# A change to a kernel

A Trainium2 kernel in Tile for eight cores. Each change is traced through the code before it is run; then its result is given, and at the end why.

## The inputs

From the reference program:

~~~python
kernel_name = 'mk_adaln_d1_jaxref_r8_40161d'
_drawn_inputs = setup_float32
def setup_float32(seed: int=0):
    np.random.seed(seed)
    _w = jnp.asarray
    def _L0_attn_setup():
        import jax, jax.numpy as jnp
        import numpy as np
        B, L, E, H = (4, 128, 128, 16)
        D = E // H
        SPARSITY = 0.4
        NEG_INF = jnp.float32(-1e+30)
        key = jax.random.key(0)
        ks = jax.random.split(key, 8)
        s = 0.02
        return {'hidden_states': jax.random.normal(ks[0], (B, L, E), jnp.float32), 'qkv_w': jax.random.normal(ks[1], (3 * E, E), jnp.float32) * s, 'qkv_b': jax.random.normal(ks[2], (3 * E,), jnp.float32) * s, 'r_w1': jax.random.normal(ks[3], (E // 4, E), jnp.float32) * s, 'r_b1': jax.random.normal(ks[4], (E // 4,), jnp.float32) * s, 'r_w2': jax.random.normal(ks[5], (H, E // 4), jnp.float32) * s, 'r_b2': jax.random.normal(ks[6], (H,), jnp.float32) * s}
    _L0_attn_in = _L0_attn_setup()
    def _L0_ffn_setup():
        import jax, jax.numpy as jnp
        import numpy as np
        B, T, D, E = (4, 128, 128, 8)
        HD = 4 * D
        key = jax.random.key(0)
        k1, k2, k3, k4 = jax.random.split(key, 4)
        std = 0.5 * D ** (-0.5)
        bound = 3.0 ** 0.5 * std
        x = jax.random.normal(k1, (B, T, D), dtype=jnp.float32)
        router_w = jax.random.normal(k2, (E, D), dtype=jnp.float32) * 0.02
        expert_fc = jax.random.uniform(k3, (E, D, HD), dtype=jnp.float32, minval=-bound, maxval=bound)
        expert_proj = jax.random.normal(k4, (E, D, HD), dtype=jnp.float32) * 0.02
        return {'x': x, 'router_w': router_w, 'expert_fc': expert_fc, 'expert_proj': expert_proj}
    _L0_ffn_in = _L0_ffn_setup()
    _L0_c = _w((lambda *s: np.random.randn(*s).astype(np.float32) * 0.05)(1, 128))
    _L0_wmod = _w((lambda *s: np.random.randn(*s).astype(np.float32) * 0.05)(128, 6 * 128) * 128 ** (-0.5))
    _d = {'L0_attn_hidden_states': _L0_attn_in['hidden_states'], 'L0_attn_qkv_w': _L0_attn_in['qkv_w'], 'L0_attn_qkv_b': _L0_attn_in['qkv_b'], 'L0_attn_r_w1': _L0_attn_in['r_w1'], 'L0_attn_r_b1': _L0_attn_in['r_b1'], 'L0_attn_r_w2': _L0_attn_in['r_w2'], 'L0_attn_r_b2': _L0_attn_in['r_b2'], 'L0_ffn_router_w': _L0_ffn_in['router_w'], 'L0_ffn_expert_fc': _L0_ffn_in['expert_fc'], 'L0_ffn_expert_proj': _L0_ffn_in['expert_proj'], 'L0_c': _L0_c, 'L0_wmod': _L0_wmod}
    _x0 = _d['L0_attn_hidden_states']
    _d['L0_attn_hidden_states'] = jax.random.normal(jax.random.fold_in(jax.random.key(0), 1), (1, 2048, 128), dtype=_x0.dtype)
    del _x0
    return _d
def setup_float32(seed=0):
    import zlib
    import numpy as np
    out = dict(_drawn_inputs(seed))
    spreads = {}
    factors = {'L0_attn_qkv_w': 8.0,
     'L0_attn_qkv_b': 8.0,
     'L0_attn_r_w1': 8.0,
     'L0_attn_r_b1': 8.0,
     'L0_attn_r_w2': 8.0}
    for name, (base, spread) in spreads.items():
        noise = np.random.default_rng([zlib.crc32(name.encode()), seed]).standard_normal(out[name].shape)
        drawn = base * np.exp(spread * noise) if base else spread * noise
        out[name] = jnp.asarray(drawn.astype(out[name].dtype))
    for name, factor in factors.items():
        out[name] = (out[name] * factor).astype(out[name].dtype)
    return out
def setup_inputs():
    return {k: jnp.asarray(v).astype(jnp.bfloat16) for k, v in setup_float32(0).items()}
~~~

## The kernel

This version passes the check below. Parts that the changes do not touch are left out, as marked.

~~~python
from concourse import bass, mybir
from concourse.kernels.custom_comms.mesh import (
    tile_mesh_allgather_device,
    tile_mesh_alltoall_device,
)
FP = mybir.dt.float32
BF = mybir.dt.bfloat16
I32 = mybir.dt.int32
U32 = mybir.dt.uint32
OP = mybir.AluOpType
AF = mybir.ActivationFunctionType
AX = mybir.AxisListType
GROUPS = [list(range(8))]
K_KEEP = 819
SL = 126
NCH = 13
LIM = 70.0
NBIG = 32
UNIT = 33.0 / (1 << 22)
STEPS = [UNIT * 4096, UNIT * 64, UNIT]
N_ACT = 1088
N_DVE = 2048 - N_ACT
def input_shard_spec():
    c8 = ("core_a", "core_b", "hbm")
    return {"L0_attn_r_w2": (c8, None), "L0_attn_r_b2": (c8,)}
def kernel(tc, ins, outs):
    nc = tc.nc
    V, A, G, T, SP = nc.vector, nc.scalar, nc.gpsimd, nc.tensor, nc.sync
    x_d = ins["L0_attn_hidden_states"]
    out_d = outs[0]
    with tc.sbuf_pool(name="sb", bufs=1) as sb:
        def st(shape, dt, name):
            return sb.tile(shape, dt, name=name, tag=name)
# ... lines 34 to 40 left out
        A.dma_start(out=ccol[:], in_=ins["L0_c"].rearrange("o d -> d o"), )
# ... lines 42 to 49 left out
        b1 = st([32, 1], BF, "b1")
# ... lines 51 to 70 left out
        ms.__enter__()
        ident = st([128, 128], BF, "ident")
        V.tensor_scalar(ident[:], col[:], pidx[:], None, op0=OP.is_equal)
        tri = st([128, 128], BF, "tri")
        V.tensor_scalar(tri[:], col[:], pidx[:], None, op0=OP.is_gt)
        idx64 = st([128, 1], FP, "idx64")
        V.tensor_scalar(idx64[:], pidx[:], 64.0, -64.0, op0=OP.is_ge, op1=OP.mult)
# ... lines 78 to 85 left out
        with nc.allow_low_precision("0/1 selection matrix"):
            V.tensor_reduce(
                rsel[:],
                ident[:].rearrange("p (g r) -> p r g", g=4)[:, 0:18, :],
                axis=AX.X,
                op=OP.add,
# ... lines 92 to 112 left out
        b2h = st([128, 3], FP, "b2h")
        G.tensor_scalar(b2h[:, 0:2], b2[:], 0.5, None, op0=OP.mult)
        G.tensor_copy(b2h[0:64, 2:3], b2h[0:64, 0:1])
        G.tensor_copy(b2h[64:128, 2:3], b2h[64:128, 1:2])
# ... lines 117 to 124 left out
        cidx = st([128, 2, 7, 16], BF, "cidx")
        G.iota(cidx[:], pattern=[[0, 2], [1, 7], [0, 16]], base=0, channel_multiplier=0, allow_small_or_imprecise_dtypes=True)
        hoff = st([128, 2, 16], FP, "hoff")
        for h in range(2):
            G.memset(hoff[:, h, :], (0.5 + 63.0 * h) / SL - 0.5)
        iota_s = st([128, 2, SL, 4], BF, "iota_s")
        for h in range(2):
            G.iota(iota_s[:, h], pattern=[[1, SL], [0, 4]], base=-63 * h, channel_multiplier=0, allow_small_or_imprecise_dtypes=True)
        kbuf = st([SL, NCH, 4, 32], BF, "kbuf")
        G.memset(kbuf[:], 0.0)
        vbuf = st([SL, NCH, 32], BF, "vbuf")
        G.memset(vbuf[:], 0.0)
        zq = st([128, 16, 4, 32], BF, "zq")
        G.memset(zq[:], 0.0)
        mfb = st([128, 16, 2], FP, "mfb")
        G.memset(mfb[:], 0.0)
        iota8 = st([128, 8], FP, "iota8")
        G.iota(iota8[:], pattern=[[1, 8]], base=0, channel_multiplier=0, allow_small_or_imprecise_dtypes=True)
        epst = st([128, 1], FP, "epst")
        G.memset(epst[:], 1e-5)
        flag = st([1, 1], I32, "flag")
        h1 = st([32, 2048], BF, "h1")
        xn = st([128, 16, 128], BF, "xn")
        hT = st([128, 2048], BF, "hT")
        qT = st([128, 2048], BF, "qT")
        qT2 = [st([128, 2048], BF, f"qT2{h}") for h in range(2)]
        s_key = st([128, 2048], FP, "s_key")
        s_tok = st([128, 2, 16], FP, "s_tok")
        mod = st([128, 6], FP, "mod")
        gab = st([128, 256], FP, "gab")
        kT = st([128, NCH * SL], BF, "kT")
        pjT = st([128, 8, 4, 128], BF, "pjT")
        rwT = st([128, 8], BF, "rwT")
        wkq = st([128, 48], BF, "wkq")
        thr4 = st([128, 2, 2], FP, "thr4")
        with tc.psum_pool(name="psf", bufs=1) as pf:
            def ps(shape, dt, name, tag, bufs=1):
                return pf.tile(shape, dt, name=name, tag=tag, bufs=2 if tag in ("a", "t") else 1)
            pd = ps([128, 512], FP, "pd", "w")
            def warm(n, src):
                for _ in range(n):
                    T.matmul(pd[:, 0 : src.shape[-1]], lhsT=ident[:], rhs=src, start=True, stop=True)
            th = st([128, 1], FP, "th")
            A.activation(th[:], ccol[:], AF.Tanh, scale=0.5)
            stats = st([128, 16, 6], FP, "stats")
            for t in range(4):
                V.bn_stats(stats[:, t, :], x_sb[:, t, :])
            for t in range(4, 16):
# ... lines 173 to 180 left out
            V.tensor_scalar(dif[:], dif[:], 0.25, 1e-5, op0=OP.mult, op1=OP.add)
            V.tensor_scalar(mean[:], mean[:], 0.5, None, op0=OP.mult)
            V.scalar_tensor_tensor(var[:], var[:], 1.0 / 128, dif[:], op0=OP.mult, op1=OP.add)
            sd = st([128, 16], FP, "sd")
# ... lines 185 to 195 left out
            def norm(t):
                if t % 8 in (1, 3, 6):
                    A.activation(xn[:, t, :], x_sb[:, t, :], AF.Identity, bias=nmr[:, t : t + 1], scale=rstd[:, t : t + 1])
                else:
                    V.tensor_scalar(xn[:, t, :], x_sb[:, t, :], mean[:, t : t + 1], rstd[:, t : t + 1], op0=OP.subtract, op1=OP.mult)
            pw1 = ps([128, 88], BF, "pw1", "a")
            T.transpose(pw1[:, 0:32], w1row[:], ident[0:32, 0:32])
            T.transpose(pw1[:, 32:80], wrow[:], ident[0:48, 0:48])
            T.transpose(pw1[:, 80:88], rwrow[:], ident[0:8, 0:8])
            pm = ps([128, 64], FP, "pm", "a")
            for k in (0, 1, 3, 4):
                for u in range(2):
                    T.matmul(pm[:, k : k + 1], lhsT=wmod[:, 128 * k : 128 * k + 128], rhs=schl[:, u : u + 1], start=u == 0, stop=u == 1)
            T.matmul(pm[:, 8:9], lhsT=bq_rep[:].rearrange("p a b -> p (a b)"), rhs=onerow[:, 0:1], start=True, stop=True)
            T.matmul(pm[:, 9:41], lhsT=onerow[:], rhs=bkv_row[:].rearrange("p a b c -> p (a b c)"), start=True, stop=True)
            T.matmul(pm[:, 41:57], lhsT=onerow[:], rhs=brow[:, 0:16], start=True, stop=True)
            for t in range(8):
                norm(t)
            w1T = st([128, 32], BF, "w1T")
            V.tensor_copy(w1T[:], pw1[:, 0:32])
            V.tensor_copy(wkq[:, 0:32].rearrange("p (h v d) -> p h v d", h=2, v=2), pw1[:, 48:80].rearrange("p (v h d) -> p h v d", v=2, h=2))
            V.tensor_copy(wkq[:, 32:48], pw1[:, 32:48])
            V.tensor_copy(wq_rep[:, :, 0:16], pw1[:, 32:48].unsqueeze(1).broadcast_to([128, 4, 16]))
            for k in (0, 3):
                V.tensor_copy(mod[:, k : k + 1], pm[:, k : k + 1])
                V.tensor_scalar(mod[:, k + 1 : k + 2], pm[:, k + 1 : k + 2], 1.0, None, op0=OP.add)
            bias = st([128, 49], FP, "bias")
            V.tensor_copy(bias[:], pm[:, 8:57])
            V.tensor_copy(rwT[:], pw1[:, 80:88])
            pkv = ps([128, 2, 512], FP, "pkv", "kv")
            pzt = ps([128, 16, 2], FP, "pzt", "zt")
            pts = {}
            phs = {}
            def tr(j):
                pts[j] = ps([128, 512], BF, "pt", "t")
                for i in range(4):
                    T.transpose(pts[j][:, 128 * i : 128 * i + 128], xn[:, 4 * j + i, :], ident[:])
            def ht(j):
                cs = slice(512 * j, 512 * j + 512)
                V.tensor_scalar(hT[:, cs], pts[j][:], mod[:, 1:2], mod[:, 0:1], op0=OP.mult, op1=OP.add)
            def hid(j):
                cs = slice(512 * j, 512 * j + 512)
                phs[j] = ps([32, 512], FP, "ph", "a")
                T.matmul(phs[j][:], lhsT=w1T[:], rhs=hT[:, cs], start=True, stop=True)
                if j % 2 == 0:
                    V.tensor_scalar(h1[:, cs], phs[j][:], b1[:], 0.0, op0=OP.add, op1=OP.max)
                else:
                    A.activation(h1[:, cs], phs[j][:], AF.Relu, bias=b1[:])
            def kq(j):
                for t in range(4 * j, 4 * j + 4):
                    T.matmul(pkv[:, t // 8, 48 * (t % 8) : 48 * (t % 8) + 48], lhsT=hT[:, 128 * t : 128 * t + 128], rhs=wkq[:], start=True, stop=True)
            def key(j):
                cs = slice(512 * j, 512 * j + 512)
                pz = ps([128, 512], FP, "pz", "a")
                T.matmul(pz[:], lhsT=w2rep[:].rearrange("p a b -> p (a b)"), rhs=h1[:, cs], start=True, stop=True)
                A.activation(s_key[:, cs], pz[:], AF.Tanh, scale=0.5, bias=b2h[:, 2:3])
            def ktok(j):
                for i in range(4):
                    t = 4 * j + i
                    T.matmul(pzt[:, t, :], lhsT=h1[:, 128 * t : 128 * t + 128], rhs=w2T[:], start=True, stop=True)
            def kvev(g):
                pv = pkv[:, g, 0:384].rearrange("p (t c) -> p t c", c=48)
                V.tensor_tensor(
                    kvr[:, :, 0:16, 8 * g : 8 * g + 8],
                    pv[:, :, 0:32].rearrange("p t (h c) -> p h c t", h=2),
                    bias[:, 1:33].rearrange("p (h c) -> p h c", h=2).unsqueeze(3).broadcast_to([128, 2, 16, 8]),
                    op=OP.add,
                )
                V.tensor_tensor(qtk[:, 8 * g : 8 * g + 8, :], pv[:, :, 32:48], bias[:, 33:49].unsqueeze(1).broadcast_to([128, 8, 16]), op=OP.add)
            qtk = st([128, 16, 16], BF, "qtk")
            warm(6, x_sb[:, 12:16, :].rearrange("p a b -> p (a b)"))
            tr(0)
            tr(1)
# ... lines 269 to 308 left out
            big = st([128, 2, 16], BF, "big")
            pqm = ps([2, 128], BF, "pqm", "t")
            pqb = ps([128, 2], FP, "pqb", "t")
            def side0():
                V.tensor_tensor(sqq[:].rearrange("p t h d -> p t (h d)"), qtk[:], qtk[:], op=OP.mult)
            def side1():
                V.tensor_reduce(qn[:], sqq[:], axis=AX.X, op=OP.add)
            def side2():
                V.tensor_reduce(qm[:], qn[:].rearrange("p t h -> p h t"), axis=AX.X, op=OP.max)
                T.transpose(pqm[:], qm[:], ident[:])
            def side3():
                V.tensor_tensor(sqk[:], kvr[:, :, 0:8, :], kvr[:, :, 0:8, :], op=OP.mult)
                V.tensor_reduce(qx[:], pqm[:], axis=AX.X, op=OP.max)
                V.tensor_scalar(qd[:], ident[0:2, 0:2], qx[:], None, op0=OP.mult)
                T.matmul(pqb[:], lhsT=ones[0:2, 2, :], rhs=qd[:], start=True, stop=True)
            def side4():
                V.tensor_reduce(kn[:], sqk[:].rearrange("p h d t -> p h t d"), axis=AX.X, op=OP.add)
            def side5():
                V.tensor_copy(qmax[:], pqb[:])
                for h in range(2):
                    V.tensor_scalar(big[:, h, :], kn[:, h, :], qmax[:, h : h + 1], 8.0 * LIM * LIM, op0=OP.mult, op1=OP.is_gt)
            sides = [side0, side1, side2, side3, side4, side5]
            acc0 = ps([128, 1], FP, "acc0", "a")
            acc1 = ps([128, 1], FP, "acc1", "kv")
            accB = ps([128, 2], FP, "accB", "zt")
            accs = [acc0, acc1]
            thr = offs[:, 0:1]
            for q in range(3):
                jv = st([128, N_DVE], BF, f"jv{q}")
                ja = st([128, N_ACT], BF, f"ja{q}")
                cv = st([128, 1], FP, f"cv{q}")
                ca = st([128, 1], FP, f"ca{q}")
                V.tensor_scalar(jv[:], s_key[:, 0:N_DVE], thr, None, op0=OP.is_ge, op1=OP.add, accum_out=cv[:])
                A.activation(ja[:], s_key[:, N_DVE:2048], AF.Sign, bias=thr, scale=-1.0, accum_out=ca[:])
                sides[2 * q]()
                c2 = st([128, 1], FP, f"c2{q}")
                if q == 0:
                    for h in range(2):
                        A.activation(s_tok[:, h, :], pzt[:, :, h], AF.Tanh, scale=0.5, bias=b2h[:, h : h + 1])
                V.scalar_tensor_tensor(c2[:], ca[:], -0.5, cv[:], op0=OP.mult, op1=OP.add)
                mk = st([128, 3], BF, f"mk{q}")
                V.tensor_scalar(mk[:], kc[:], c2[:], None, op0=OP.is_le)
                if q < 2:
                    T.matmul(accs[q][:], lhsT=blk[:, q, :], rhs=mk[:, 2:3], start=q == 0, stop=True)
                if q == 0:
                    T.matmul(acc1[:], lhsT=blk[:, q, :], rhs=mk[:, 2:3], start=True, stop=False)
                T.matmul(accB[:], lhsT=ones[:, q, :], rhs=mk[:, 0:2], start=q == 0, stop=q == 2)
                sides[2 * q + 1]()
                if q < 2:
                    nthr = st([128, 1], FP, f"thr{q}")
                    V.scalar_tensor_tensor(nthr[:], accs[q][:], UNIT, offs[:, q + 1 : q + 2], op0=OP.mult, op1=OP.add)
                    thr = nthr[:]
                warm(5, jv[:, 0:512])
            def queries(g):
                pq = ps([128, 2, 512], FP, "pq", "kv")
                for k in range(2):
                    c0 = 1024 * g + 512 * k
                    T.matmul(pq[:, k, :], lhsT=wq_rep[:].rearrange("p a b -> p (a b)"), rhs=hT[:, c0 : c0 + 512], start=True, stop=True)
                A.activation(qT[:, 1024 * g : 1024 * g + 1024], pq[:].rearrange("p a b -> p (a b)"), AF.Identity, bias=bias[:, 0:1])
            V.tensor_scalar(thr4[:, 0, :], accB[:], UNIT, lo_c + STEPS[2], op0=OP.mult, op1=OP.add)
            V.tensor_scalar(thr4[:, 1, :], accB[:], UNIT, lo_c, op0=OP.mult, op1=OP.add)
            m = st([128, 3, 2, 16], BF, "m")
            V.tensor_tensor(m[:, 1], s_tok[:], thr4[:, 0, :].unsqueeze(2).broadcast_to([128, 2, 16]), op=OP.is_ge)
# ... lines 372 to 382 left out
            queries(0)
            pp = ps([128, 6, 16], FP, "pp", "a")
            T.matmul(pp[:], lhsT=tri[:], rhs=inc[:, :, 15:16].broadcast_to([128, 6, 16]), start=True, stop=False)
            T.matmul(pp[:], lhsT=ident[:], rhs=inc[:], start=False, stop=False)
            T.matmul(pp[:, 4:6, :], lhsT=ones[:, 2, :], rhs=inc[:, 2:4, 15:16].broadcast_to([128, 2, 16]), start=False, stop=False)
            T.matmul(pp[:, 2:6, :].rearrange("p (a h) t -> p a h t", a=2), lhsT=ones[:, 2, :], rhs=inc[:, 0:2, 15:16].broadcast_to([128, 2, 16]).unsqueeze(1).broadcast_to([128, 2, 2, 16]), start=False, stop=True)
            tb = st([128, 2, 16], BF, "tb")
            V.tensor_tensor(tb[:], big[:], m[:, 2], op=OP.mult)
# ... lines 391 to 393 left out
            V.scalar_tensor_tensor(nf[:], nt[:], 64.0, inc[:, 0:2, 15], op0=OP.mult, op1=OP.add)
            pf2 = ps([1, 2], FP, "pf2", "a")
            T.matmul(pf2[:], lhsT=ones[:, 2, 0:1], rhs=nf[:], start=True, stop=True)
            queries(1)
            ppf = pp[:].rearrange("p a t -> p (a t)")
            m2 = st([128, 3, 2, 16], FP, "m2")
            V.scalar_tensor_tensor(m2[:].rearrange("p k h t -> p (k h t)"), ppf, float(K_KEEP), m[:].rearrange("p k h t -> p (k h t)"), op0=OP.is_le, op1=OP.mult)
            BIG = 2048.0
# ... lines 402 to 406 left out
            chf = st([128, 2, 16], FP, "chf")
            V.scalar_tensor_tensor(chf[:], pos[:], 1.0 / SL, hoff[:], op0=OP.mult, op1=OP.add)
            M23 = float(3 << 22)
            V.tensor_scalar(chf[:], chf[:], M23, -M23, op0=OP.add, op1=OP.add)
            slot = st([128, 2, 16], BF, "slot")
            V.scalar_tensor_tensor(slot[:], chf[:], -float(SL), pos[:], op0=OP.mult, op1=OP.add)
            chb = st([128, 2, 16], BF, "chb")
            V.tensor_copy(chb[:], chf[:])
            fl = st([1, 1], FP, "fl")
            warm(10, jv[:, 0:512])
            oh = st([128, 2, 7, 16], BF, "oh")
            S = [st([128, 4, SL, 4], BF, f"S{h}") for h in range(2)]
            X = [st([128, 4, 119, 4], BF, f"X{h}") for h in range(2)]
            def onehot(h, u):
                ts = slice(8 * u, 8 * u + 8)
                gs = slice(2 * u, 2 * u + 2)
                V.tensor_tensor(
                    S[h][:, gs],
                    iota_s[:, h, :, 0:4].unsqueeze(1).broadcast_to([128, 2, SL, 4]),
                    slot[:, h, ts].rearrange("p (g r) -> p g r", r=4).unsqueeze(2).broadcast_to([128, 2, SL, 4]),
                    op=OP.is_equal,
                )
                if h == 0 and u == 0:
                    V.tensor_tensor(oh[:], cidx[:], chb[:].unsqueeze(2).broadcast_to([128, 2, 7, 16]), op=OP.is_equal)
                for g in range(2 * u, 2 * u + 2):
                    V.tensor_tensor(
                        X[h][:, g].rearrange("p (c k) r -> p c k r", c=7),
                        kvr[:, h, :, 4 * g : 4 * g + 4].unsqueeze(1).broadcast_to([128, 7, 17, 4]),
                        oh[:, h, :, 4 * g : 4 * g + 4].unsqueeze(2).broadcast_to([128, 7, 17, 4]),
                        op=OP.mult,
                    )
            def compact(h, u, px):
                for t in range(8 * u, 8 * u + 8):
                    T.matmul(px[:].rearrange("p a b -> p (a b)"), lhsT=S[h][:, t // 4, :, t % 4], rhs=X[h][:, t // 4, :, t % 4], start=t == 0, stop=t == 15)
            def fill(h, px):
                c0 = 6 * h
                V.tensor_scalar(kbuf[:, c0 : c0 + 7, :, 8 * h : 8 * h + 8], px[:, :, 0:8].unsqueeze(2).broadcast_to([SL, 7, 4, 8]), 1.0 / 8.0**0.5, None, op0=OP.mult)
                V.tensor_scalar(kbuf[:, c0 : c0 + 7, :, 16 + h], px[:, :, 16:17].broadcast_to([SL, 7, 4]), -1.0, None, op0=OP.mult)
                if h == 0:
                    A.copy(vbuf[:, c0 : c0 + 7, 9 * h : 9 * h + 9], px[:, :, 8:17])
                else:
                    V.tensor_copy(vbuf[:, c0 : c0 + 7, 9 * h : 9 * h + 9], px[:, :, 8:17])
            def kt(c0, n, pool, tag, eng):
                pk = pool.tile([128, 4, SL], FP, name="pk", tag=tag, bufs=2 if tag == "a" else 1)
                for k in range(n):
                    T.matmul(pk[:, k, :], lhsT=kbuf[:, c0 + k].rearrange("p a b -> p (a b)"), rhs=ident[0:SL, 0:SL], start=True, stop=True)
                kTv = kT[:, c0 * SL : (c0 + n) * SL]
                pkv2 = pk[:, 0:n, :].rearrange("p a b -> p (a b)")
                if eng is V:
                    V.tensor_copy(kTv, pkv2)
                else:
                    A.copy(kTv, pkv2)
            px0 = ps([SL, 7, 17], FP, "px", "t")
            onehot(0, 0)
            compact(0, 0, px0)
            warm(3, jv[:, 0:512])
            onehot(0, 1)
            compact(0, 1, px0)
            warm(4, jv[:, 0:512])
            V.tensor_reduce(fl[:], pf2[:], axis=AX.X, op=OP.max)
            V.tensor_scalar(flag[:], fl[:], float(NBIG) + 0.5, None, op0=OP.is_gt)
            fill(0, px0)
            kt(0, 4, pf, "a", A)
            kt(4, 2, pf, "a", V)
            warm(4, jv[:, 0:512])
        snd = st([18, 8, 256], BF, "snd")
        rcv = st([18, 8, 256], BF, "rcv")
        with tc.psum_pool(name="psa", bufs=1, reuse_waits="tile") as pa:
            rv = nc.values_load(flag[0:1, 0:1], engines=[mybir.EngineType.PE, mybir.EngineType.DVE], min_val=0, max_val=1, skip_runtime_bounds_check_because="the value is the result of a comparison, 0 or 1")
            def true_max(h):
                with tc.If(rv > 0):
                    for t in range(16):
                        part = sb.tile([128, 2], FP, name="part", tag="part", bufs=2)
                        for k in range(2):
                            pmx = pa.tile([128, 512], FP, name="pmx", tag="x", bufs=1)
                            T.matmul(pmx[:, 0:410], lhsT=qT[0:32, 128 * t : 128 * t + 128], rhs=kT[0:32, 819 * h + 409 * k : 819 * h + 409 * k + 410], start=True, stop=True)
                            V.tensor_reduce(part[:, k : k + 1], pmx[:, 0:410], axis=AX.X, op=OP.max)
                        V.tensor_tensor(mfb[:, t, h : h + 1], part[:, 0:1], part[:, 1:2], op=OP.max)
            def shift_a(h, j):
                pm1 = pa.tile([128, 4, NBIG], FP, name="pm1", tag="x", bufs=1)
                for i in range(4):
                    t = 4 * j + i
                    T.matmul(pm1[:, i], lhsT=qT[0:32, 128 * t : 128 * t + 128], rhs=kT[0:32, 819 * h : 819 * h + NBIG], start=True, stop=True)
                mxt = sb.tile([128, 4], FP, name="mxt", tag="mxt", bufs=2)
                V.tensor_reduce(mxt[:], pm1[:], axis=AX.X, op=OP.max)
                V.tensor_tensor(
                    zq[:, 4 * j : 4 * j + 4, :, 16 + h],
                    mxt[:].unsqueeze(2).broadcast_to([128, 4, 4]),
                    mfb[:, 4 * j : 4 * j + 4, h : h + 1].broadcast_to([128, 4, 4]),
                    op=OP.max,
                )
            def shift_b(h, j):
                pq2 = pa.tile([128, 512], FP, name="pq2", tag="x", bufs=1)
                cs = slice(512 * j, 512 * j + 512)
                for i in range(4):
                    t = 4 * j + i
                    T.matmul(pq2[:, 128 * i : 128 * i + 128], lhsT=zq[:, t].rearrange("p a b -> p (a b)"), rhs=ident[:], start=True, stop=True)
                V.tensor_tensor(qT2[h][:, cs], pq2[:], qT[:, cs], op=OP.add)
            def gates():
                scb = st([128, 2, 128], BF, "scb")
                V.tensor_copy(scb[:], schl[:].unsqueeze(2).broadcast_to([128, 2, 128]))
                pg = pa.tile([128, 256], FP, name="pg", tag="x", bufs=1)
                for k, mm in enumerate((2, 5)):
                    for u in range(2):
                        T.matmul(pg[:, 128 * k : 128 * k + 128], lhsT=scb[:, u, :], rhs=wmod[:, 128 * mm : 128 * mm + 128], start=u == 0, stop=u == 1)
                gsg = st([128, 256], FP, "gsg")
                V.tensor_scalar(gsg[:], pg[:], 0.0, 2.0, op0=OP.is_ge, op1=OP.mult)
                gng = st([128, 256], FP, "gng")
                V.tensor_scalar(gng[:], pg[:], -1.0, 0.25, op0=OP.mult, op1=OP.max)
                V.tensor_tensor(gab[:], pg[:], gng[:], op=OP.max)
                V.scalar_tensor_tensor(gab[:], gsg[:], -1.0, gab[:], op0=OP.add, op1=OP.mult)
            def scores(g):
                pst = pa.tile([SL, 3, 512], FP, name="pst", tag="s", bufs=2)
                for k, (j, c) in enumerate(g):
                    r = 32 * (c % 4)
                    T.matmul(pst[:, k, :], lhsT=kT[r : r + 32, SL * c : SL * c + SL], rhs=qT2[c // 6 if c < 12 else 1][r : r + 32, 512 * j : 512 * j + 512], start=True, stop=True)
                pT = sb.tile([SL, 3, 512], BF, name="pT", tag="pT", bufs=4)
                n = len(g)
                A.activation(pT[:, 0:n, :], pst[:, 0:n, :], AF.Exp)
                return pT
            def proj_t(e):
                pp2 = pa.tile([128, 4, 128], BF, name="pp2", tag="x", bufs=1)
                for j in range(4):
                    T.transpose(pp2[:, j, :], pj_sb[:, e, 128 * j : 128 * j + 128], ident[:])
                V.tensor_copy(pjT[:, e], pp2[:])
            po = {}
            oT = {}
            def values(g, pT):
                for k, (j, c) in enumerate(g):
                    h = 0 if c < 6 else 1
                    if c in (0, 6):
                        po[h, j] = pa.tile([128, 512], FP, name="po", tag="o", bufs=1)
                    r = 32 * (c % 4)
                    T.matmul(po[h, j][r : r + 32, :], lhsT=vbuf[:, c, :], rhs=pT[:, k, :], start=c - 6 * h < 4, stop=c >= (2 if h == 0 else 9))
                    if c in (5, 12):
                        oT[h, j] = st([128, 512], BF, f"oT{h}{j}")
                        V.tensor_copy(oT[h, j][:], po[h, j][:])
            def fold(j):
                pc = pa.tile([18, 512], FP, name="pc", tag="x", bufs=1)
                T.matmul(pc[:], lhsT=rsel[:], rhs=oT[0, j][:], start=True, stop=False)
                T.matmul(pc[:], lhsT=rsel[:], rhs=oT[1, j][:], start=False, stop=True)
                V.tensor_copy(snd[:, 2 * j : 2 * j + 2, :], pc[:].rearrange("p (a b) -> p a b", a=2))
            groups = []
            for j in range(4):
                groups += [[(j, c) for c in r] for r in ((0, 1, 2), (3, 4, 5))]
            for j in range(4):
                groups += [[(j, c) for c in r] for r in ((6, 7, 8), (9, 10), (11, 12))]
            px1 = []
            def b0():
                onehot(1, 0)
                px1.append(pa.tile([SL, 7, 17], FP, name="px", tag="x", bufs=1))
                compact(1, 0, px1[0])
            def b1():
                onehot(1, 1)
                compact(1, 1, px1[0])
                fill(1, px1[0])
            extra = {
                0: [b0],
                1: [b1],
                2: [lambda: shift_a(0, 2), lambda: shift_b(0, 2)],
                3: [lambda: kt(6, 4, pa, "x", V)],
                4: [lambda: shift_a(0, 3), lambda: shift_b(0, 3)],
                5: [lambda: kt(10, 3, pa, "x", V), lambda: true_max(1)],
                6: [lambda: shift_a(1, 0), lambda: shift_b(1, 0)],
                7: [lambda: shift_a(1, 1), lambda: shift_b(1, 1)],
                8: [gates],
                9: [lambda: proj_t(0)],
                10: [lambda: shift_a(1, 2)],
                11: [lambda: shift_b(1, 2)],
                12: [lambda: fold(0), lambda: proj_t(1)],
                13: [lambda: shift_a(1, 3)],
                14: [lambda: shift_b(1, 3), lambda: proj_t(2)],
                15: [lambda: fold(1), lambda: proj_t(3)],
                16: [lambda: proj_t(4), lambda: proj_t(5)],
                17: [lambda: proj_t(6), lambda: proj_t(7)],
                18: [lambda: fold(2)],
            }
            true_max(0)
            shift_a(0, 0)
            shift_b(0, 0)
            pend = [(groups[0], scores(groups[0]))]
            shift_a(0, 1)
            shift_b(0, 1)
            for gi in range(len(groups)):
                if gi + 1 < len(groups):
                    g = groups[gi + 1]
                    pend.append((g, scores(g)))
                values(*pend.pop(0))
                for f in extra.get(gi, ()):
                    f()
            fold(3)
        tile_mesh_alltoall_device(tc, rcv[:], snd[:], "R p S c -> S p R c", replica_groups=GROUPS)
        with tc.psum_pool(name="pse", bufs=1) as pe:
            def ps2(shape, dt, name, tag, bufs):
                return pe.tile(shape, dt, name=name, tag=tag, bufs=bufs)
            pat = ps2([128, 2, 8, 18], FP, "pat", "a", 2)
            for u in range(2):
                for R in range(8):
                    T.matmul(pat[:, u, R, :], lhsT=rcv[:, R, 128 * u : 128 * u + 128], rhs=ident[0:18, 0:18], start=True, stop=True)
            patv = pat[:].rearrange("p u r (h k) -> p (u r h) k", h=2)
            rs = st([128, 32], FP, "rs")
            V.reciprocal(rs[:], patv[:, :, 8])
            x2 = st([128, 2, 128], FP, "x2")
            V.tensor_tensor(x2[:].rearrange("p u (g k) -> p (u g) k", k=8), patv[:, :, 0:8], rs[:].unsqueeze(2).broadcast_to([128, 32, 8]), op=OP.mult)
# ... lines 611 to 626 left out
            for u in range(2):
                T.transpose(ph2[:, u, :], xn2[:, u, :], ident[:])
            V.tensor_scalar(h2T[:], ph2[:], mod[:, 4:5], mod[:, 3:4], op0=OP.mult, op1=OP.add)
            plg = ps2([128, 2, 8], FP, "plg", "a", 2)
            for u in range(2):
                T.matmul(plg[:, u, :], lhsT=h2T[:, u, :], rhs=rwT[:], start=True, stop=True)
            lg = st([128, 2, 8], FP, "lg")
            V.tensor_copy(lg[:], plg[:])
# ... lines 635 to 642 left out
            for u in range(2):
                V.tensor_scalar(mask[:, u, :], iota8[:], mif[:, u : u + 1], None, op0=OP.is_equal)
            diag = st([128, 2, 8, 128], BF, "diag")
            for u in range(2):
                for e in range(8):
                    V.tensor_scalar(diag[:, u, e, :], ident[:], mask[:, u, e : e + 1], None, op0=OP.mult)
            ph3 = ps2([128, 2, 128], BF, "ph3", "a", 2)
            for u in range(2):
                T.transpose(ph3[:, u, :], h2T[:, u, :], ident[:])
            h2 = st([128, 2, 128], BF, "h2")
            V.tensor_copy(h2[:], ph3[:])
            h2m = st([128, 8, 2, 128], BF, "h2m")
            for u in range(2):
                for k in range(2):
                    pmk = ps2([128, 4, 128], FP, "pmk", "b", 2)
                    T.matmul(pmk[:], lhsT=h2[:, u, :], rhs=diag[:, u, 4 * k : 4 * k + 4, :], start=True, stop=True)
                    if k == 0:
                        V.tensor_copy(h2m[:, 4 * k : 4 * k + 4, u, :], pmk[:])
                    else:
                        A.copy(h2m[:, 4 * k : 4 * k + 4, u, :], pmk[:])
            act = st([128, 4, 256], BF, "act")
            rel = st([128, 4, 256], BF, "rel")
# ... lines 665 to 674 left out
            for u in range(2):
                ysb = st([128, 8, 128], BF, f"ysb{u}")
                for k in range(2):
# ... lines 678 to 680 left out
                    if k == 0:
                        V.tensor_copy(ysb[:, 0:4, :], py[:])
                    else:
                        A.copy(ysb[:, 4:8, :], py[:])
                pz2 = ps2([128, 128], FP, "pz2", "a", 2)
                for e in range(8):
# ... lines 687 to 689 left out
                V.tensor_tensor(res[:, u, :], t1[:], x2[:, u, :], op=OP.add)
        ms.__exit__(None, None, None)
        tile_mesh_allgather_device(tc, every[:], res[:].rearrange("p u d -> p (u d)"), "R p f -> S p R f", replica_groups=GROUPS)
        SP.dma_start(out=out_d[0].rearrange("(p t) d -> p (t d)", t=16), in_=every[:].rearrange("p r f -> p (r f)"))
~~~

## The check

Each version is built for the chip and then run in the instruction-level simulator with its race detector on. The run must end, and the outputs must be finite and agree with the reference within bounds. A version can fail by a data race, a semaphore race, a deadlock, NaN or inf, wrong values, a read of memory that it has not written, or a refusal by the build. The simulator fills memory that was never written with NaN and refuses most reads of bytes that still belong to an earlier tile. Tile gives a tile its slot at its first write; tiles of one tag take their slots in the order in which the code first writes them, while other ready work may be reordered; a deadlock over slots is found when the kernel is built.

## Change 1, to the kernel above

~~~diff
--- before.py
+++ after.py
@@ -157,6 +157,8 @@
         rwT = st([128, 8], BF, "rwT")
         wkq = st([128, 48], BF, "wkq")
         thr4 = st([128, 2, 2], FP, "thr4")
+        psx = tc.psum_pool(name="psx", bufs=1)
+        pxp = psx.__enter__()
         with tc.psum_pool(name="psf", bufs=1) as pf:
             def ps(shape, dt, name, tag, bufs=1):
                 return pf.tile(shape, dt, name=name, tag=tag, bufs=2 if tag in ("a", "t") else 1)
@@ -223,7 +225,7 @@
             V.tensor_copy(bias[:], pm[:, 8:57])
             V.tensor_copy(rwT[:], pw1[:, 80:88])
             pkv = ps([128, 2, 512], FP, "pkv", "kv")
-            pzt = ps([128, 16, 2], FP, "pzt", "zt")
+            pzt = pxp.tile([128, 16, 2], FP, name="pzt", tag="x")
             pts = {}
             phs = {}
             def tr(j):
@@ -330,7 +332,7 @@
             sides = [side0, side1, side2, side3, side4, side5]
             acc0 = ps([128, 1], FP, "acc0", "a")
             acc1 = ps([128, 1], FP, "acc1", "kv")
-            accB = ps([128, 2], FP, "accB", "zt")
+            accB = pxp.tile([128, 2], FP, name="accB", tag="x")
             accs = [acc0, acc1]
             thr = offs[:, 0:1]
             for q in range(3):
@@ -437,7 +439,7 @@
                     )
             def compact(h, u, px):
                 for t in range(8 * u, 8 * u + 8):
-                    T.matmul(px[:].rearrange("p a b -> p (a b)"), lhsT=S[h][:, t // 4, :, t % 4], rhs=X[h][:, t // 4, :, t % 4], start=t == 0, stop=t == 15)
+                    T.matmul(px.rearrange("p a b -> p (a b)"), lhsT=S[h][:, t // 4, :, t % 4], rhs=X[h][:, t // 4, :, t % 4], start=t == 0, stop=t == 15)
             def fill(h, px):
                 c0 = 6 * h
                 V.tensor_scalar(kbuf[:, c0 : c0 + 7, :, 8 * h : 8 * h + 8], px[:, :, 0:8].unsqueeze(2).broadcast_to([SL, 7, 4, 8]), 1.0 / 8.0**0.5, None, op0=OP.mult)
@@ -456,19 +458,22 @@
                     V.tensor_copy(kTv, pkv2)
                 else:
                     A.copy(kTv, pkv2)
-            px0 = ps([SL, 7, 17], FP, "px", "t")
+            px = pxp.tile([SL, 2, 128], FP, name="px", tag="x")
+            pxv = [px[:, h, 0:119].rearrange("p (c k) -> p c k", c=7) for h in range(2)]
             onehot(0, 0)
-            compact(0, 0, px0)
-            warm(3, jv[:, 0:512])
+            compact(0, 0, pxv[0])
+            warm(1, jv[:, 0:512])
             onehot(0, 1)
-            compact(0, 1, px0)
-            warm(4, jv[:, 0:512])
+            compact(0, 1, pxv[0])
+            onehot(1, 0)
             V.tensor_reduce(fl[:], pf2[:], axis=AX.X, op=OP.max)
             V.tensor_scalar(flag[:], fl[:], float(NBIG) + 0.5, None, op0=OP.is_gt)
-            fill(0, px0)
+            fill(0, pxv[0])
             kt(0, 4, pf, "a", A)
-            kt(4, 2, pf, "a", V)
-            warm(4, jv[:, 0:512])
+            kt(4, 2, pf, "a", A)
+            compact(1, 0, pxv[1])
+            warm(2, jv[:, 0:512])
+            onehot(1, 1)
         snd = st([18, 8, 256], BF, "snd")
         rcv = st([18, 8, 256], BF, "rcv")
         with tc.psum_pool(name="psa", bufs=1, reuse_waits="tile") as pa:
@@ -478,12 +483,12 @@
                     for t in range(16):
                         part = sb.tile([128, 2], FP, name="part", tag="part", bufs=2)
                         for k in range(2):
-                            pmx = pa.tile([128, 512], FP, name="pmx", tag="x", bufs=1)
+                            pmx = pxp.tile([128, 512], FP, name="pmx", tag="x")
                             T.matmul(pmx[:, 0:410], lhsT=qT[0:32, 128 * t : 128 * t + 128], rhs=kT[0:32, 819 * h + 409 * k : 819 * h + 409 * k + 410], start=True, stop=True)
                             V.tensor_reduce(part[:, k : k + 1], pmx[:, 0:410], axis=AX.X, op=OP.max)
                         V.tensor_tensor(mfb[:, t, h : h + 1], part[:, 0:1], part[:, 1:2], op=OP.max)
             def shift_a(h, j):
-                pm1 = pa.tile([128, 4, NBIG], FP, name="pm1", tag="x", bufs=1)
+                pm1 = pxp.tile([128, 4, NBIG], FP, name="pm1", tag="x")
                 for i in range(4):
                     t = 4 * j + i
                     T.matmul(pm1[:, i], lhsT=qT[0:32, 128 * t : 128 * t + 128], rhs=kT[0:32, 819 * h : 819 * h + NBIG], start=True, stop=True)
@@ -496,16 +501,23 @@
                     op=OP.max,
                 )
             def shift_b(h, j):
-                pq2 = pa.tile([128, 512], FP, name="pq2", tag="x", bufs=1)
+                pq2 = pxp.tile([128, 512], FP, name="pq2", tag="x")
                 cs = slice(512 * j, 512 * j + 512)
+                T.matmul(pq2[:], lhsT=ident[:], rhs=qT[:, cs], start=True, stop=False)
                 for i in range(4):
                     t = 4 * j + i
-                    T.matmul(pq2[:, 128 * i : 128 * i + 128], lhsT=zq[:, t].rearrange("p a b -> p (a b)"), rhs=ident[:], start=True, stop=True)
-                V.tensor_tensor(qT2[h][:, cs], pq2[:], qT[:, cs], op=OP.add)
+                    T.matmul(pq2[:, 128 * i : 128 * i + 128], lhsT=zq[:, t].rearrange("p a b -> p (a b)"), rhs=ident[:], start=False, stop=i == 3)
+                if (h, j) == (0, 0):
+                    for k in range(4):
+                        T.matmul(dummy[:], lhsT=ident[:], rhs=hT[:, 0:512], start=True, stop=True)
+                    A.copy(qT2[h][:, 0:256], pq2[:, 0:256])
+                    V.tensor_copy(qT2[h][:, 256:512], pq2[:, 256:512])
+                else:
+                    V.tensor_copy(qT2[h][:, cs], pq2[:])
             def gates():
                 scb = st([128, 2, 128], BF, "scb")
                 V.tensor_copy(scb[:], schl[:].unsqueeze(2).broadcast_to([128, 2, 128]))
-                pg = pa.tile([128, 256], FP, name="pg", tag="x", bufs=1)
+                pg = pxp.tile([128, 256], FP, name="pg", tag="x")
                 for k, mm in enumerate((2, 5)):
                     for u in range(2):
                         T.matmul(pg[:, 128 * k : 128 * k + 128], lhsT=scb[:, u, :], rhs=wmod[:, 128 * mm : 128 * mm + 128], start=u == 0, stop=u == 1)
@@ -525,7 +537,7 @@
                 A.activation(pT[:, 0:n, :], pst[:, 0:n, :], AF.Exp)
                 return pT
             def proj_t(e):
-                pp2 = pa.tile([128, 4, 128], BF, name="pp2", tag="x", bufs=1)
+                pp2 = pxp.tile([128, 4, 128], BF, name="pp2", tag="x")
                 for j in range(4):
                     T.transpose(pp2[:, j, :], pj_sb[:, e, 128 * j : 128 * j + 128], ident[:])
                 V.tensor_copy(pjT[:, e], pp2[:])
@@ -542,7 +554,7 @@
                         oT[h, j] = st([128, 512], BF, f"oT{h}{j}")
                         V.tensor_copy(oT[h, j][:], po[h, j][:])
             def fold(j):
-                pc = pa.tile([18, 512], FP, name="pc", tag="x", bufs=1)
+                pc = pxp.tile([18, 512], FP, name="pc", tag="x")
                 T.matmul(pc[:], lhsT=rsel[:], rhs=oT[0, j][:], start=True, stop=False)
                 T.matmul(pc[:], lhsT=rsel[:], rhs=oT[1, j][:], start=False, stop=True)
                 V.tensor_copy(snd[:, 2 * j : 2 * j + 2, :], pc[:].rearrange("p (a b) -> p a b", a=2))
@@ -551,50 +563,55 @@
                 groups += [[(j, c) for c in r] for r in ((0, 1, 2), (3, 4, 5))]
             for j in range(4):
                 groups += [[(j, c) for c in r] for r in ((6, 7, 8), (9, 10), (11, 12))]
-            px1 = []
-            def b0():
-                onehot(1, 0)
-                px1.append(pa.tile([SL, 7, 17], FP, name="px", tag="x", bufs=1))
-                compact(1, 0, px1[0])
-            def b1():
-                onehot(1, 1)
-                compact(1, 1, px1[0])
-                fill(1, px1[0])
-            extra = {
-                0: [b0],
-                1: [b1],
-                2: [lambda: shift_a(0, 2), lambda: shift_b(0, 2)],
-                3: [lambda: kt(6, 4, pa, "x", V)],
-                4: [lambda: shift_a(0, 3), lambda: shift_b(0, 3)],
-                5: [lambda: kt(10, 3, pa, "x", V), lambda: true_max(1)],
-                6: [lambda: shift_a(1, 0), lambda: shift_b(1, 0)],
-                7: [lambda: shift_a(1, 1), lambda: shift_b(1, 1)],
-                8: [gates],
-                9: [lambda: proj_t(0)],
-                10: [lambda: shift_a(1, 2)],
-                11: [lambda: shift_b(1, 2)],
-                12: [lambda: fold(0), lambda: proj_t(1)],
-                13: [lambda: shift_a(1, 3)],
-                14: [lambda: shift_b(1, 3), lambda: proj_t(2)],
-                15: [lambda: fold(1), lambda: proj_t(3)],
-                16: [lambda: proj_t(4), lambda: proj_t(5)],
-                17: [lambda: proj_t(6), lambda: proj_t(7)],
-                18: [lambda: fold(2)],
-            }
+            def kt_b():
+                pk = pa.tile([128, 2, 512], FP, name="pk", tag="s", bufs=2)
+                for k in range(7):
+                    T.matmul(pk[:, k // 4, SL * (k % 4) : SL * (k % 4) + SL], lhsT=kbuf[:, 6 + k].rearrange("p a b -> p (a b)"), rhs=ident[0:SL, 0:SL], start=True, stop=True)
+                for k, n in ((0, 4), (1, 3)):
+                    V.tensor_copy(kT[:, (6 + 4 * k) * SL : (6 + 4 * k + n) * SL], pk[:, k, 0 : n * SL])
+            dummy = pa.tile([128, 512], FP, name="dummy", tag="o", bufs=1)
+            compact(1, 1, pxv[1])
+            fill(1, pxv[1])
             true_max(0)
             shift_a(0, 0)
             shift_b(0, 0)
             pend = [(groups[0], scores(groups[0]))]
+            kt_b()
             shift_a(0, 1)
-            shift_b(0, 1)
+            ex = {
+                0: [lambda: shift_b(0, 1)],
+                1: [lambda: shift_a(0, 2)],
+                2: [lambda: shift_b(0, 2)],
+                3: [lambda: shift_a(0, 3)],
+                4: [lambda: shift_b(0, 3)],
+                5: [lambda: true_max(1), lambda: shift_a(1, 0)],
+                6: [lambda: shift_b(1, 0)],
+                7: [lambda: shift_a(1, 1)],
+                8: [lambda: shift_b(1, 1)],
+                9: [lambda: shift_a(1, 2)],
+                10: [lambda: shift_b(1, 2)],
+                11: [lambda: shift_a(1, 3)],
+                12: [lambda: shift_b(1, 3)],
+                13: [lambda: fold(0)],
+                14: [lambda: proj_t(0)],
+                15: [lambda: fold(1)],
+                16: [lambda: proj_t(1)],
+                17: [lambda: proj_t(2)],
+                18: [lambda: fold(2)],
+                19: [lambda: proj_t(3)],
+            }
             for gi in range(len(groups)):
                 if gi + 1 < len(groups):
                     g = groups[gi + 1]
                     pend.append((g, scores(g)))
+                for f in ex.get(gi, ()):
+                    f()
                 values(*pend.pop(0))
-                for f in extra.get(gi, ()):
-                    f()
             fold(3)
+            for e in range(4, 8):
+                proj_t(e)
+            gates()
+        psx.__exit__(None, None, None)
         tile_mesh_alltoall_device(tc, rcv[:], snd[:], "R p S c -> S p R c", replica_groups=GROUPS)
         with tc.psum_pool(name="pse", bufs=1) as pe:
             def ps2(shape, dt, name, tag, bufs):
~~~

### Trace

1. Hunks in order.
- Pool `psx` (bufs=1) is entered before `psf`; handle `pxp`.
- `pzt` and `accB` move from tag `zt` of `psf` to tag `x` of `psx`.
- `compact` takes an access pattern: `px.rearrange(...)`.
- `px` becomes one [126, 2, 128] tile in `psx`; `pxv[0]` and `pxv[1]` are its halves. `onehot(1, 0)`, `compact(1, 0)` and `onehot(1, 1)` move into the `psf` block; `kt(4, 2)` evacuates on ScalarE.
- `pmx`, `pm1`, `pq2`, `pg`, `pp2`, `pc` move to `pxp`, tag `x`.
- `shift_b` adds qT through the PE; for (0, 0) it also writes `dummy` and splits the evacuation.
- `b0` and `b1` go; `kt_b` uses tag `s`; `ex` replaces `extra` and runs before `values`; four `proj_t` and `gates` run last; `psx` exits.

2. Bank totals. In `psf`: `w` 1, `a` 2, `kv` 2 (4096 bytes), `t` 2, formerly `zt` 1, which makes 8. Now 7, plus `psx` 1, is 8. The largest `x` tile is `[128, 512]` FP, 2048 bytes, one bank. In `psa`: `s` is 3 banks × 2 = 6, `o` 1, formerly `x` 1. Now 7 plus `psx` 1, again 8. `kt_b`'s `pk` is 4096 bytes inside a 6144-byte slot. The `pse` block opens after `psx.__exit__`. Nesting is last-in first-out: `psx` encloses `psf` and `psa`. Space fits.

3. Slot order on tag `x`, one slot. `pzt` is written by `ktok` and last read by the two Tanh activations at q == 0; these precede `T.matmul(accB[:]...)` in the loop body. `accB` is last read by the two `thr4` lines, before `compact(0, 0, pxv[0])`. `px` is last read in `fill(1, pxv[1])`, before `true_max(0)` and `shift_a(0, 0)`. After that each `x` tile is written and evacuated inside one function. Does any earlier tile need an access that the code writes after its successor's first write? None does, so no slot cycle arises.

4. Two accumulation groups share px's bank. Group 0 starts at t = 0 in `compact(0, 0)`, continues in `compact(0, 1)` and stops at t = 15. Group 1's t = 0 comes in `compact(1, 0)`, after that. The Trainium skill's PSUM page states that a starting matmul clears the written-bits of the whole bank in its quadrants but not the data. Could that spoil group 0? Its accumulation is finished, and `fill(0, pxv[0])` only reads data. Could it spoil group 1? Between `compact(1, 0)` and `compact(1, 1)` no other matmul targets that bank: `kt` and `warm` write tags `a` and `w`, and no other `x` tile may take the slot. t = 8..15 therefore add to t = 0..7. `fill(0)` reads on VectorE and ScalarE while the PE might begin `compact(1, 0)` in the same bank; same-bank accesses of two engines within a tensor are serialized by the tracker, and both are one tile. Columns 119..127 of each half are never read.

5. Shapes of the views. `px[:, h, 0:119]` splits into 7 × 17 with strides 17 and 1, so `compact` merges it back to 119 contiguous columns, matching X's 119. `fill` indexes `px[:, :, 0:8]`, `8:17`, `16:17`, legal on the three-dimensional view.

6. Inputs of the moved work. `onehot(1, u)` needs `oh[:, 1]`; `onehot(0, 0)` computed all of `oh`. S[1] and X[1] are separate tiles, so holding them early overwrites nothing. `kbuf` chunk 6 gets head 0's columns from `fill(0)` and head 1's from `fill(1)`, different columns. `kt_b` follows both.

7. `kt_b` by hand. k = 0: bank 0 columns 0..125, chunk 6. k = 3: bank 0 columns 378..503. k = 4: bank 1 columns 0..125, chunk 10. k = 6: columns 252..377, chunk 12. Evacuation: `kT[:, 756:1260]` from 504 columns, and `kT[:, 1260:1638]` from 378 columns; kT has 13·126 = 1638. Each matmul starts and finishes alone, so repeated starts in one bank lose nothing.

8. `true_max(0)` reads kT columns 0..818, of which 756..818 belong to chunk 6. Who writes them first? In the printed lines `kt_b` follows it, so these columns are unwritten there. The read stands inside `with tc.If(rv > 0)`, taken only when `pf2` exceeds NBIG. In the version before, `kt(6, 4, ...)` also came at extra 3, after `true_max(0)`, and the inputs and the flag's arithmetic do not change. Since that version passes, either the branch is not taken on these inputs or the columns are filled by lines left out. Neither depends on this diff, so the suspicion adds nothing new. `true_max(1)` at 5 follows `kt_b`.

9. `shift_b` arithmetic. `T.matmul(pq2[:], lhsT=ident[:], rhs=qT[:, cs], start=True, stop=False)` writes 512 columns and sets their bits; four matmuls with start=False add zq's transpose to 128 columns each. The bits are set, so they accumulate, giving qT + zqᵀ in fp32, rounded once to bf16 as before. Only the last quarter carries stop=True. Does that matter? The PSUM page says the last-matmul flag has no observable effect, and `pp` already ends with a stop on a part of its columns and is read whole. For (0, 0), ScalarE and VectorE read disjoint columns of one bank, which would collide if concurrent; both read one tile, so the tracker serializes them.

10. `dummy`: tag `o`, slot taken at its first write in `shift_b(0, 0)`, before `po[0, 0]` is first written in `values`. It is never read; its release follows its four matmuls. hT[:, 0:512] is written long before. The name is bound before `shift_b(0, 0)` runs.

11. Loop schedule. Groups 0–7 are head 0, two per j; 8–19 are head 1, three per j. `scores` of group gi+1 is emitted at gi, ahead of `ex[gi]`. Group 2 (j=1) is emitted at 1; `shift_b(0, 1)` is at 0. Group 4 at 3 against 2; group 6 at 5 against 4; group 8 at 7 against 6; group 11 at 10 against 8; group 14 at 13 against 10; group 17 at 16 against 12. Each qT2 slice precedes its use. Head 1 shifts also need zq column 16 for chunk 6; `shift_a(0, j)` wrote it before.

12. Folds now run before `values(gi)`. oT[1, 0] is written at group 10, fold(0) at 13; group 13 against fold(1) at 15; group 16 against fold(2) at 18; group 19 against fold(3) after the loop. `proj_t` covers 0–3 in `ex` and 4–7 after it. `gates` fills `gab` before the `pse` block.

13. Tag `s`: scores 0 and `pk` take the two slots, scores 1 waits for the first Exp or for `kt_b`'s copies, all emitted already. Tag `o` keeps its order; `pT` has four slots for at most two pending.

14. Forecast: no fault follows. The riskiest new access is the second accumulation group in px's bank; it closes because group 0's stop at t = 15 precedes group 1's start, and `fill(1, pxv[1])` precedes every later `x` tile. The residual doubt is the builder's treatment of the long-lived `psx` pool inside the If block.

Verdict before the run: it passes the check (chance of passing: 86 in 100).

### Result

The version passed the check.

## Why change 1 passed

A near version deadlocked:

~~~text
concourse.bass_interp.DeadlockException: Deadlock detected!
Tile pmx_621 (needed by I-619, BassTileConditionalBlock from kernel.py::482) is waiting for a slot of tag 'x' of pool 'psx' (bufs=1); all of that tag's slots are held by px_552.
If the tiles on a line above must be live at the same time, raise bufs= for their tag or give some of them another tag.
Core 0, ins I-748, InstMatmult from kernel.py::442 deadlocked waiting for instruction I-619, BassTileConditionalBlock from kernel.py::482 to start in instruction I-748
Core 0, ins I-749, InstMatmult from kernel.py::442 deadlocked waiting for instruction I-748, InstMatmult from kernel.py::442 to start in instruction I-749
[cut]
~~~

From that version to this one:

~~~diff
--- before.py
+++ after.py
@@ -571,7 +571,7 @@
                     V.tensor_copy(kT[:, (6 + 4 * k) * SL : (6 + 4 * k + n) * SL], pk[:, k, 0 : n * SL])
             dummy = pa.tile([128, 512], FP, name="dummy", tag="o", bufs=1)
-            true_max(0)
             compact(1, 1, pxv[1])
             fill(1, pxv[1])
+            true_max(0)
             shift_a(0, 0)
             shift_b(0, 0)
~~~

Seven kinds of PSUM tile now share tag `x` of `psx`, which has one slot, with `pzt` and `accB` before them. The tile that stays live longest is `px`: it is first written by `compact(0, 0, pxv[0])` inside the `psf` block and last used in `fill(1, pxv[1])` inside the `psa` block. A later `x` tile written between those two calls would need a slot that cannot yet be free.

The order `compact(1, 1, pxv[1])`, `fill(1, pxv[1])`, `true_max(0)` prevents that. All accesses to `px` are issued before `pmx` is first written inside `tc.If(rv > 0)`, so `px` can be released.

The near version calls `true_max(0)` first. Its message says `pmx_621`, needed by the conditional block I-619, waits for the slot held by `px_552`, while the matmul I-748 waits for I-619 to start. By the hunk numbers, line 442 is the matmul of `compact`, and the only `compact` call placed behind that block is `compact(1, 1, pxv[1])`, so I-748 belongs to it. The block waits for `px` to be released, and the release waits for matmuls placed behind the block. Whether the branch would be taken does not matter.

The deciding rule, whose first half the message states, is that a tile waits while all slots of its tag are held; where `manual_schedule` fixes the engines' order, as here, the code's call order decides whether the holder can finish.

On a chip. No chip run of this version is shown, and a pass in the simulator leaves that open.

The trace in hindsight. The forecast was right. Step 3 decided it: it places the last read of `px` in `fill(1, pxv[1])`, "before `true_max(0)` and `shift_a(0, 0)`". Step 14 names that same order, and the near version confirms it.

None of the trace's steps is false. The bank totals of 8, the `kT` ranges up to 1638 and the schedule of scores against shifts recount correctly.

Step 8 closed the early read of `kT` columns 756..818 from the earlier pass and on left-out lines, so it is not settled from printed code; the taken branch was not shown to run. The pass settles step 14's doubt about the builder's treatment of `psx` around the If block: the kernel was built.

To carry over. When tiles from several phases are moved onto one single-slot tag, find the tile that lives across the phase boundary and check that its last use is written before the next tile's first write, including a write inside a conditional block.
